# A change to a kernel

A Trainium2 kernel in raw Bass. Each change is traced through the code before it is run; then its result is given, and at the end why.

## The inputs

From the reference program:

~~~python
kernel_name = 'mk_cond_resid_d2_seqx_r8_3fe478'
~~~

The reference program's inputs, by name, type and shape:

~~~text
x: float32 [8, 128, 128]
itok_B_0_8: int32 [8]
itok_B_0_2: int32 [8]
L0_cond_W1: float32 [10, 128, 32]
L0_cond_b1: float32 [10, 32]
L0_cond_W2: float32 [10, 32, 128]
L0_cond_b2: float32 [10, 128]
L0_cond_gamma: float32 [10, 128]
L0_cond_beta: float32 [10, 128]
L1_cond_expert_wi: float32 [4, 128, 512]
L1_cond_expert_wo: float32 [4, 512, 128]
L1_cond_share_wi: float32 [3, 128, 512]
L1_cond_share_wo: float32 [3, 512, 128]
L1_cond_gate_vecs: float32 [3, 4]
L1_cond_gate_w1: float32 [512, 128]
L1_cond_gate_w2: float32 [128, 4]
~~~

## The kernel

This version passes the check below. Lines that stand in the diff are not repeated here, as marked.

~~~python
from contextlib import ExitStack
import concourse.bass as bass
from concourse import mybir
def conditional_residual_mlps(
    nc: bass.Bass,
    x: bass.AP,
    language: bass.AP,
    kind: bass.AP,
    W1: bass.AP,
    b1: bass.AP,
    W2: bass.AP,
    b2: bass.AP,
    gamma: bass.AP,
    beta: bass.AP,
    expert_wi: bass.AP,
    expert_wo: bass.AP,
    share_wi: bass.AP,
    share_wo: bass.AP,
    gate_vecs: bass.AP,
    gate_w1: bass.AP,
    gate_w2: bass.AP,
    out: bass.AP,
):
    f32 = mybir.dt.float32
    f32r = mybir.dt.float32r
    i32 = mybir.dt.int32
    ALU = mybir.AluOpType
    ACT = mybir.ActivationFunctionType
    AX = mybir.AxisListType
    B, S, D = x.shape
    L, _, A = W1.shape
    E, _, F = expert_wi.shape
    SH = share_wi.shape[0]
    T = gate_vecs.shape[0]
    G = SH + 1
    P = 128
    HB = P // A
    NH = B // HB
    HT = HB * S
    FC = F // P
    M = SH + E
    EPS = 1e-5
    assert S == P and D == P and HT == 512 and E == T + 1 and NH == 2 and FC == 4
    ORDER = [[0, 1, 2, 3, 4, 5, 6], [3, 4, 5, 6, 0, 1, 2]]
    RUNS = [(h, m) for h in range(NH) for m in ORDER[h]]
# ... lines 46 to 51 stand in the diff
        def sb(name, shape, dt=f32):
            return ctx.enter_context(nc.sbuf_tensor(name, shape, dt))
        def sem(name):
            return ctx.enter_context(nc.semaphore(name))
        x_in = sb("x_in", [P, B, D])
        lang_p = sb("lang_p", [P, B], i32)
        kind_p = sb("kind_p", [P, B], i32)
        W1s = sb("W1s", [P, B, A])
        W2s = sb("W2s", [P, NH, D])
        b1_l = sb("b1_l", [L, HB, A])
        par_l = sb("par_l", [L, 3, D])
        gv = sb("gv", [P, T, E])
        gw1 = sb("gw1", [P, G, D])
        gw2 = sb("gw2", [P, G])
        w_raw = sb("w_raw", [P, 2, M, F])
        ident = sb("ident", [P, P])
        ones = sb("ones", [P, P])
# ... lines 69 to 92 stand in the diff
        gs = sb("gs", [P, T])
        kind_f = sb("kind_f", [P, B])
        wt = sb("wt", [P, 2, T, B])
        wexp = sb("wexp", [P, E, B])
        gprod = sb("gprod", [P, NH, HB, G])
        gmax = sb("gmax", [P, NH, HB])
        ge = sb("ge", [P, NH, HB, G])
# ... lines 100 to 115 stand in the diff
        s_w1 = [sem(f"s_w1_half{h}") for h in range(NH)]
        s_w2 = [sem(f"s_w2_half{h}") for h in range(NH)]
# ... lines 118 to 131 stand in the diff
        s_h0a = [sem(f"s_h0a{h}") for h in range(NH)]
        s_y = sem("s_y")
        s_xb = sem("s_xb")
# ... lines 135 to 144 stand in the diff
        s_mm1 = sem("s_mm1")
        s_hh = sem("s_hh")
        s_hl = sem("s_hl")
        s_mm2 = sem("s_mm2")
        s_out = sem("s_out")
        s_gvq = sem("s_gvq")
        s_gve = sem("s_gve")
        s_gvp = sem("s_gvp")
        s_wexp = sem("s_wexp")
        s_ga = sem("s_ga")
        s_gp = sem("s_gp")
        s_gl = sem("s_gl")
        s_gd = sem("s_gd")
        s_ge = sem("s_ge")
        s_g = sem("s_g")
        s_comb = sem("s_comb")
        s_ot = sem("s_ot")
        s_o = sem("s_o")
        s_store = sem("s_store")
        s_dve = sem("s_dve")
        s_pool = sem("s_pool")
        def half(h):
            return slice(h * HB, (h + 1) * HB)
        def cols(h):
# ... lines 169 to 174 stand in the diff
        READS[LAST] = HB
        def reads_until(r):
            return sum(READS[:r + 1])
        block = ctx.enter_context(nc.Block())
        @block.sync
        def _(sp):
            sp.dma_start(lang_p[:, :], on_all(language)).then_inc(s_lang, 16)
            sp.dma_start(x_in[:, half(0), :], x[half(0), :, :].rearrange("b s d -> s b d")).then_inc(s_x[0], 16)
            def load_wi(m):
                src = share_wi[m, :, :] if m < SH else expert_wi[m - SH, :, :]
                sp.dma_start(w_raw[:, 0, m, :], src).then_inc(s_wi[m], 16)
            def load_wo(m):
                src = share_wo[m, :, :] if m < SH else expert_wo[m - SH, :, :]
                sp.dma_start(w_raw[:, 1, m, :].rearrange("p (c d) -> p c d", d=D),
                             src.rearrange("(c p) d -> p c d", p=P)).then_inc(s_wo[m], 16)
            def load_adapters(h):
                langs = [sp.value_load(lang_p[0:1, b:b + 1], min_val=0, max_val=L - 1)
                         for b in range(h * HB, (h + 1) * HB)]
                for j, lang in enumerate(langs):
                    sp.dma_start(W1s[:, h * HB + j, :],
                                 W1[bass.ds(lang, 1), :, :].rearrange("l d a -> (l d) a")).then_inc(s_w1[h], 16)
# ... lines 196 to 205 stand in the diff
                load_wi(m)
                load_wo(m)
            sp.dma_start(gw1[:, :, :], gate_w1.rearrange("(i p) d -> p i d", p=P)).then_inc(s_gate, 16)
            sp.dma_start(gw2[:, :], gate_w2).then_inc(s_gate, 16)
            for b in range(B):
                sp.wait_ge(s_o, b + 1)
                sp.dma_start(out[b, :, :], o_sb[:, b, :]).then_inc(s_store, 16)
            sp.wait_ge(s_store, 16 * B)
        @block.gpsimd
        def _(pool):
            chain = [0]
            def link(ins):
                chain[0] += 1
                ins.then_inc(s_pool, 1)
                pool.wait_ge(s_pool, chain[0])
            nc.gpsimd.iota(lang_no[:, :], pattern=[[0, 1]], base=0, channel_multiplier=1,
                           allow_small_or_imprecise_dtypes=True).then_inc(s_langno, 1)
# ... lines 223 to 253 stand in the diff
            link(nc.gpsimd.tensor_copy(kind_f[:, :], kind_p[:, :]))
            pool.wait_ge(s_gvp, 1)
            for k in range(2):
                for t in range(T):
                    dst = wexp[:, E - 1 if k else 0, :] if t == (T - 1) * k else wt[:, k, t, :]
                    link(nc.gpsimd.tensor_scalar(dst, kind_f[:, :], float(t), gq[:, t, t + k:t + k + 1],
                                                 ALU.is_equal, ALU.mult))
            nc.gpsimd.tensor_tensor(wexp[:, 1:E - 1, :], wt[:, 0, 1:T, :], wt[:, 1, 0:T - 1, :],
# ... lines 262 to 295 stand in the diff
                act.wait_ge(s_out, reads_until(r - 1)) if r else None
                nc.scalar.activation(mix[:, 1 + m, cols(h)], acc[r % 2][:, :], ACT.Copy).then_inc(s_out, 1)
# ... lines 298 to 325 stand in the diff
            def link(ins):
# ... lines 327 to 332 stand in the diff
            nc.vector.tensor_scalar(onehot[:, :], lang_f[:, :], lang_no[:, :], None, ALU.is_equal).then_inc(s_onehot, 1)
            def x_transposed(h):
                dve.wait_ge(s_xt, h + 1)
                nc.vector.tensor_copy(xT[:, cols(h)], xt_ps[:, :]).then_inc(s_xtc, 1)
            def adapter_relu(h, js):
                dve.wait_ge(s_h0, h + 1)
                dve.wait_ge(s_zero, 1)
# ... lines 340 to 371 stand in the diff
                nc.vector.tensor_tensor(wl[:, k, m, :], w_raw[:, k, m, :], wh[:, k, m, :].bitcast(f32),
# ... lines 373 to 381 stand in the diff
                dst, src, w = mix[:, 0, seq(b)], acc[r % 2][:, seq(j)], wexp[:, m - SH, b:b + 1]
                if j == 0:
                    dve.wait_ge(s_mm2, (r + 1) * FC)
                    dve.wait_ge(s_out, reads_until(r - 1)) if r else None
                if m == SH:
                    dve.wait_ge(s_wexp, 1)
                    nc.vector.tensor_scalar(dst, src, w, None, ALU.mult).then_inc(s_out, 1)
                else:
                    nc.vector.scalar_tensor_tensor(out=dst, in0=src, scalar=w, in1=dst, op0=ALU.mult,
                                                   op1=ALU.add).then_inc(s_out, 1)
# ... lines 392 to 403 stand in the diff
            def gate_weights(h):
                dve.wait_ge(s_ge, h + 1)
                link(nc.vector.tensor_reduce(gsum[:, h, :], ge[:, h, :, :], AX.X, ALU.add))
                link(nc.vector.reciprocal(grec[:, h, :], gsum[:, h, :]))
# ... lines 408 to 491 stand in the diff
                pe.wait_ge(s_x[h], 16)
                if h:
                    pe.wait_ge(s_xtc, h)
                for j in range(HB):
                    mm = nc.tensor.transpose(xt_ps[:, seq(j)], x_in[:, h * HB + j, :], ident[:, :])
                mm.then_inc(s_xt, 1)
            def adapter_in(h):
                pe.wait_ge(s_xtc, h + 1)
                pe.wait_ge(s_w1[h], 16 * HB)
                if h:
                    pe.wait_ge(s_h0a[h - 1], HB)
                nc.tensor.matmul(w1_ps[:, :], W1s[:, half(h), :], xT[:, cols(h)],
                                 start=True, stop=True).then_inc(s_h0, 1)
            def residual(h):
                if h:
                    pe.wait_ge(s_xtc, NH)
                nc.tensor.matmul(y_ps[h][:, :], ident[:, :], x_in[:, half(h), :], start=True, stop=False,
                                 skip_group_check=True)
                for j in range(HB):
                    nc.tensor.matmul(y_ps[h][:, seq(j)], onehot[:, h * HB + j:h * HB + j + 1].to_broadcast([L, P]),
                                     par_l[:, 0, :], start=False, stop=False, skip_group_check=True)
            def adapter_out(h):
                pe.wait_ge(s_w2[h], 16 * HB)
                pe.wait_ge(s_h0a[h], HB)
                for j in range(HB):
# ... lines 517 to 533 stand in the diff
                if c == 0 and h == 0:
# ... lines 535 to 547 stand in the diff
                nc.tensor.matmul(dst, wh[:, 0, m, w], lo, start=False, stop=True).then_inc(s_mm1, 1)
            def second_product(u):
                r, c = UNITS[u]
                h, m = RUNS[r]
                dst, w = acc[r % 2][:, :], slice(c * P, (c + 1) * P)
# ... lines 553 to 621 stand in the diff
        'L0_cond_beta', 'L1_cond_expert_wi', 'L1_cond_expert_wo', 'L1_cond_share_wi', 'L1_cond_share_wo',
        'L1_cond_gate_vecs', 'L1_cond_gate_w1', 'L1_cond_gate_w2']
def kernel(**inputs):
    import numpy as _np
    import concourse.bacc as _bacc
    from concourse import mybir as _mybir
    from concourse.bass_utils import run_bass_kernel_spmd as _run
    nc = _bacc.Bacc("TRN2", target_bir_lowering=False, num_devices=1)
    arrays, args = {}, []
    for name in _INS:
        a = _np.ascontiguousarray(inputs[name])
        arrays[f"in_{name}_dram"] = a
        args.append(nc.dram_tensor(f"in_{name}_dram", a.shape, _mybir.dt.from_np(a.dtype), kind="ExternalInput").ap())
    shape = inputs['x'].shape
    args.append(nc.dram_tensor("out_0_dram", shape, _mybir.dt.from_np(_np.dtype('float32')),
                               kind="ExternalOutput").ap())
    conditional_residual_mlps(nc, *args)
    r = _run(nc, [arrays], core_ids=[0])
    return r.results[0]["out_0_dram"]
~~~

## The check

Each version is built for the chip and then run in the instruction-level simulator with its race detector on. The run must end, and the outputs must be finite and agree with the reference within bounds. A version can fail by a data race, a semaphore race, a deadlock, NaN or inf, wrong values, a read of memory that it has not written, or a refusal by the build. The simulator fills memory that was never written with NaN and refuses most reads of bytes that still belong to an earlier tile.

## Change 1, to the kernel above

~~~diff
--- before.py
+++ after.py
@@ -46,6 +46,13 @@
     UNITS = [(r, c) for r in range(len(RUNS)) for c in range(FC)]
     LAST = len(RUNS) - 1
     HALF_RUNS = M
+    WARM = 8
+    NBUF = 3
+    AHEAD = NBUF - 1
+    PAIR = 2
+    PAIRS = B // PAIR
+    FIRST = HALF_RUNS * FC + 18
+    RESULTS = [8, 10, 12, 14]
     GATE = 3
     ctx = ExitStack()
     with ctx:
@@ -69,24 +76,27 @@
         lang_no = sb("lang_no", [L, 1])
         lang_f = sb("lang_f", [L, B])
         onehot = sb("onehot", [L, B])
-        b1_c = sb("b1_c", [P, B])
-        par = sb("par", [P, B, 2, D])
+        cols_c = sb("cols_c", [P, 3, B])
+        warm = sb("warm", [P, HT], mybir.dt.bfloat16)
         xT = sb("xT", [P, B * S])
         hbd = sb("hbd", [P, NH, HT])
-        x_beta = sb("x_beta", [P, B, D])
-        yg = sb("yg", [P, B, D])
+        xT_beta = sb("xT_beta", [P, B * S])
+        z = sb("z", [P, B, D])
         stats = sb("stats", [P, B, 6])
         mv = sb("mv", [P, B, 2])
-        minus_half = sb("minus_half", [P, HB])
+        minus_half = sb("minus_half", [P, PAIR])
         ve = sb("ve", [P, B])
         rstd = sb("rstd", [P, B])
-        x1 = sb("x1", [P, B, D])
+        x1T = sb("x1T", [P, B * S])
         x1h = sb("x1h", [P, B * S], f32r)
         x1l = sb("x1l", [P, B * S], f32r)
         wh = sb("wh", [P, 2, M, F], f32r)
         wl = sb("wl", [P, 2, M, F], f32r)
-        hh = sb("hh", [P, 2, HT], f32r)
-        hl = sb("hl", [P, 2, HT], f32r)
+        hh = sb("hh", [P, NBUF, HT], f32r)
+        hl = sb("hl", [P, NBUF, HT], f32r)
+        fh = sb("fh", [P, FC * HB], f32r)
+        fl = sb("fl", [P, FC * HB], f32r)
+        first_out = sb("first_out", [P, HB])
         mix = sb("mix", [P, G, B * S])
         gq = sb("gq", [P, T, E])
         gm = sb("gm", [P, T])
@@ -100,16 +110,24 @@
         gsum = sb("gsum", [P, NH, HB])
         grec = sb("grec", [P, NH, HB])
         g = sb("g", [P, NH, HB, G])
+        prod = sb("prod", [P, G, S])
+        prod2 = sb("prod2", [P, G // 2, S])
+        prod1 = sb("prod1", [P, S])
         comb = sb("comb", [P, B, S])
         o_sb = sb("o_sb", [P, B, D])
         bank = [ctx.enter_context(nc.psum_tensor(f"bank{n}", [P, 512], f32)) for n in range(8)]
-        h_ps = bank[0:2]
-        acc = bank[2:4]
-        xt_ps = bank[4]
-        y_ps = [bank[6], bank[4]]
-        w1_ps = bank[5]
-        x1_ps = bank[7]
-        t_ps = [bank[4], bank[6]]
+        h_ps = bank[0:NBUF]
+        cols_ps = bank[0]
+        acc = bank[3:5]
+        xt_ps = bank[5]
+        w1_ps = bank[6]
+        y_ps = [bank[7], bank[5]]
+        zt_ps = [bank[1:3], [bank[6], bank[5]]]
+        gh_ps = bank[6]
+        gl_ps = bank[7]
+        t_ps = [bank[5], bank[7]]
+        fh_ps = bank[6]
+        fo_ps = bank[7]
         s_lang, s_kind, s_b1in, s_par, s_gv, s_gate = (
             sem(n) for n in ("s_lang", "s_kind", "s_b1in", "s_par", "s_gv", "s_gate"))
         s_x = [sem(f"s_x_half{h}") for h in range(NH)]
@@ -118,14 +136,14 @@
         s_wi = [sem(f"s_wi{m}") for m in range(M)]
         s_wo = [sem(f"s_wo{m}") for m in range(M)]
         s_ident = sem("s_ident")
+        s_gb = sem("s_gb")
         s_ones = sem("s_ones")
         s_langno = sem("s_langno")
         s_zero = sem("s_zero")
         s_onehot = sem("s_onehot")
-        s_b1 = sem("s_b1")
-        s_b1c = sem("s_b1c")
-        s_pb = sem("s_pb")
-        s_pbc = sem("s_pbc")
+        s_warm = sem("s_warm")
+        s_cols = sem("s_cols")
+        s_colsc = sem("s_colsc")
         s_xt = sem("s_xt")
         s_xtc = sem("s_xtc")
         s_h0 = sem("s_h0")
@@ -135,10 +153,11 @@
         s_stat = sem("s_stat")
         s_mv = sem("s_mv")
         s_rstd = sem("s_rstd")
-        s_cent = sem("s_cent")
+        s_z = sem("s_z")
+        s_zt = sem("s_zt")
         s_x1 = sem("s_x1")
-        s_x1t = sem("s_x1t")
         s_x1h = sem("s_x1h")
+        s_fm, s_fh, s_fl, s_fo, s_foc = (sem(n) for n in ("s_fm", "s_fh", "s_fl", "s_fo", "s_foc"))
         s_x1l = sem("s_x1l")
         s_wh = [sem(f"s_wh{m}") for m in range(M)]
         s_wl = [sem(f"s_wl{m}") for m in range(M)]
@@ -169,6 +188,8 @@
             return slice(h * HT, (h + 1) * HT)
         def seq(b):
             return slice(b * S, (b + 1) * S)
+        def pair(n):
+            return slice(n * PAIR * S, (n + 1) * PAIR * S)
         def on_all(row):
             return row.rearrange("(a b) -> a b", a=1).to_broadcast([P, B])
         READS = [1 if m < SH else HB for _, m in RUNS]
@@ -196,10 +217,10 @@
                 for j, lang in enumerate(langs):
                     sp.dma_start(W2s[A * j:A * j + A, h, :],
                                  W2[bass.ds(lang, 1), :, :].rearrange("l a d -> (l a) d")).then_inc(s_w2[h], 16)
+            sp.dma_start(x_in[:, half(1), :], x[half(1), :, :].rearrange("b s d -> s b d")).then_inc(s_x[1], 16)
+            load_wi(0)
             sp.wait_ge(s_lang, 16)
             load_adapters(0)
-            sp.dma_start(x_in[:, half(1), :], x[half(1), :, :].rearrange("b s d -> s b d")).then_inc(s_x[1], 16)
-            load_wi(0)
             load_wo(0)
             load_adapters(1)
             for m in range(1, M):
@@ -223,31 +244,24 @@
             link(nc.gpsimd.memset(ident[:, :], 0.0))
             nc.gpsimd.affine_select(out=ident[:, :], in_=ident[:, :], compare_op=ALU.not_equal, fill=1.0,
                                     base=0, pattern=[[-1, P]], channel_multiplier=1).then_inc(s_ident, 1)
+            pool.dma_start(par_l[:, 1, :], gamma).then_inc(s_gb, 16)
+            pool.dma_start(par_l[:, 2, :], beta).then_inc(s_gb, 16)
             pool.dma_start(gv[:, :, :].rearrange("p t e -> p (t e)"),
                            gate_vecs.rearrange("(o t) e -> o (t e)", o=1).to_broadcast([P, T * E])).then_inc(s_gv, 16)
             pool.dma_start(kind_p[:, :], on_all(kind)).then_inc(s_kind, 16)
-            nc.gpsimd.memset(hbd[:, :, :], 0.0).then_inc(s_zero, 1)
-            nc.gpsimd.memset(ones[:, :], 1.0).then_inc(s_ones, 1)
             link(nc.gpsimd.memset(minus_half[:, :], -0.5))
-            def add_beta(h):
-                pool.wait_ge(s_x[h], 16)
-                pool.wait_ge(s_pbc, HB * (h + 1))
-                nc.gpsimd.tensor_tensor(x_beta[:, half(h), :], x_in[:, half(h), :], par[:, half(h), 1, :],
-                                        ALU.add).then_inc(s_xb, 1)
-            def inverse_deviation(h):
-                pool.wait_ge(s_mv, HB * (h + 1))
-                link(nc.gpsimd.tensor_scalar(ve[:, half(h)], mv[:, half(h), 1], EPS, None, ALU.add))
-                nc.gpsimd.tensor_tensor(rstd[:, half(h)], ve[:, half(h)], minus_half[:, :],
-                                        ALU.pow).then_inc(s_rstd, 1)
+            def inverse_deviation(n):
+                pool.wait_ge(s_mv, PAIR * (n + 1))
+                b = slice(n * PAIR, (n + 1) * PAIR)
+                link(nc.gpsimd.tensor_scalar(ve[:, b], mv[:, b, 1], EPS, None, ALU.add))
+                nc.gpsimd.tensor_tensor(rstd[:, b], ve[:, b], minus_half[:, :], ALU.pow).then_inc(s_rstd, 1)
             def weights_low(m):
                 for k in range(2):
                     pool.wait_ge(s_wh[m], k + 1)
                     nc.gpsimd.tensor_tensor(wl[:, k, m, :], w_raw[:, k, m, :], wh[:, k, m, :].bitcast(f32),
                                             ALU.subtract).then_inc(s_wl[m], 1)
-            add_beta(0)
-            inverse_deviation(0)
-            add_beta(1)
-            inverse_deviation(1)
+            for n in range(PAIRS):
+                inverse_deviation(n)
             weights_low(1)
             weights_low(2)
             pool.wait_ge(s_kind, 16)
@@ -262,34 +276,42 @@
                                     ALU.add).then_inc(s_wexp, 1)
             for m in range(SH, M):
                 weights_low(m)
+            pool.wait_ge(s_g, 1)
+            for b in range(HB):
+                link(nc.gpsimd.tensor_tensor(prod[:, :, :], mix[:, :, seq(b)],
+                                             g[:, 0, b, :].unsqueeze(2).to_broadcast([P, G, S]), ALU.mult))
+                link(nc.gpsimd.tensor_tensor(prod2[:, :, :], prod[:, 0:2, :], prod[:, 2:4, :], ALU.add))
+                link(nc.gpsimd.tensor_tensor(prod1[:, :], prod2[:, 0, :], prod2[:, 1, :], ALU.add))
+                nc.gpsimd.tensor_tensor(comb[:, b, :], prod1[:, :], x1T[:, seq(b)], ALU.add).then_inc(s_comb, 1)
         @block.scalar
         def _(act):
             act.dma_start(b1_l[:, :, :], b1.rearrange("l (r a) -> l r a", r=1).to_broadcast([L, HB, A])).then_inc(s_b1in, 16)
-            for n, v in enumerate((b2, gamma, beta)):
-                act.dma_start(par_l[:, n, :], v).then_inc(s_par, 16)
-            def copy_params(b):
-                act.wait_ge(s_pb, b + 1)
-                nc.scalar.activation(par[:, b, :, :].rearrange("p n d -> p (n d)"), bank[b % 4][:, 0:2 * D],
-                                     ACT.Copy).then_inc(s_pbc, 1)
+            act.dma_start(par_l[:, 0, :], b2).then_inc(s_par, 16)
+            def add_beta(h):
+                act.wait_ge(s_colsc, 1)
+                act.wait_ge(s_xtc, h + 1)
+                for b in range(h * HB, (h + 1) * HB):
+                    nc.scalar.activation(xT_beta[:, seq(b)], xT[:, seq(b)], ACT.Identity,
+                                         bias=cols_c[:, 2, b:b + 1]).then_inc(s_xb, 1)
             def adapter_relu(h, js):
                 act.wait_ge(s_h0, h + 1)
-                act.wait_ge(s_b1c, 1)
+                act.wait_ge(s_colsc, 1)
                 act.wait_ge(s_zero, 1)
                 for j in js:
                     rows = slice(A * j, A * j + A)
                     nc.scalar.activation(hbd[rows, h, seq(j)], w1_ps[rows, seq(j)], ACT.Relu,
-                                         bias=b1_c[rows, h * HB + j:h * HB + j + 1]).then_inc(s_h0a[h], 1)
-            def x1_high(h):
-                act.wait_ge(s_x1t, h + 1)
-                nc.scalar.activation(x1h[:, cols(h)], x1_ps[:, :], ACT.Copy).then_inc(s_x1h, 1)
+                                         bias=cols_c[rows, 0, h * HB + j:h * HB + j + 1]).then_inc(s_h0a[h], 1)
+            def x1_high(n):
+                act.wait_ge(s_x1, n + 1)
+                nc.scalar.activation(x1h[:, pair(n)], x1T[:, pair(n)], ACT.Copy).then_inc(s_x1h, 1)
             def weights_high(m, k):
                 act.wait_ge((s_wi, s_wo)[k][m], 16)
                 nc.scalar.activation(wh[:, k, m, :], w_raw[:, k, m, :], ACT.Copy).then_inc(s_wh[m], 1)
             def hidden_high(u):
                 act.wait_ge(s_mm1, u + 1)
-                if u >= 2:
-                    act.wait_ge(s_mm2, u - 1)
-                nc.scalar.activation(hh[:, u % 2, :], h_ps[u % 2][:, :], ACT.Relu).then_inc(s_hh, 1)
+                if u >= NBUF:
+                    act.wait_ge(s_mm2, u - NBUF + 1)
+                nc.scalar.activation(hh[:, u % NBUF, :], h_ps[u % NBUF][:, :], ACT.Relu).then_inc(s_hh, 1)
             def shared_output(r):
                 h, m = RUNS[r]
                 act.wait_ge(s_mm2, (r + 1) * FC)
@@ -298,28 +320,47 @@
             def gate_exp(h):
                 act.wait_ge(s_gd, h + 1)
                 nc.scalar.activation(ge[:, h, :, :], ge[:, h, :, :], ACT.Exp).then_inc(s_ge, 1)
-            for b in range(HB):
-                copy_params(b)
+            def first_high():
+                act.wait_ge(s_fm, 1)
+                nc.scalar.activation(fh[:, :], fh_ps[:, 0:FC * HB], ACT.Relu).then_inc(s_fh, 1)
+            def first_output():
+                act.wait_ge(s_fo, 1)
+                nc.scalar.activation(first_out[:, :], fo_ps[:, 0:HB], ACT.Copy).then_inc(s_foc, 1)
+            def result(b):
+                act.wait_ge(s_ot, b + 1)
+                nc.scalar.activation(o_sb[:, b, :], t_ps[b % 2][:, 0:S], ACT.Copy).then_inc(s_o, 1)
+            weights_high(0, 0)
+            add_beta(0)
+            adapter_relu(0, (0, 1))
             act.wait_ge(s_gvq, 1)
             nc.scalar.activation(gq[:, :, :], gq[:, :, :], ACT.Exp).then_inc(s_gve, 1)
-            adapter_relu(0, (0, 1))
-            for b in range(HB, B):
-                copy_params(b)
-            weights_high(0, 0)
+            weights_high(0, 1)
+            add_beta(1)
             adapter_relu(1, range(HB))
-            weights_high(0, 1)
             x1_high(0)
+            x1_high(1)
             for u, (r, c) in enumerate(UNITS):
                 hidden_high(u)
-                if u == 2:
-                    x1_high(1)
+                if u == 3:
+                    x1_high(2)
+                if u == 4:
+                    x1_high(3)
                 if r < M - 1 and c in (0, 1):
                     weights_high(r + 1, c)
-                if c == 0 and r and RUNS[r - 1][1] < SH:
+                if c == 2 and r and RUNS[r - 1][1] < SH:
                     shared_output(r - 1)
-                if u == HALF_RUNS * FC + GATE + 1:
+                v = u - HALF_RUNS * FC - GATE
+                if v == 4:
                     gate_exp(0)
+                if v - AHEAD in RESULTS:
+                    result(RESULTS.index(v - AHEAD))
+                if u == FIRST + 2:
+                    first_high()
+                if u == FIRST + 5:
+                    first_output()
             gate_exp(1)
+            for b in range(HB, B):
+                result(b)
         @block.vector
         def _(dve):
             chain = [0]
@@ -327,6 +368,9 @@
                 chain[0] += 1
                 ins.then_inc(s_dve, 1)
                 dve.wait_ge(s_dve, chain[0])
+            nc.vector.memset(warm[:, :], 0.0).then_inc(s_warm, 1)
+            nc.vector.memset(hbd[:, :, :], 0.0).then_inc(s_zero, 1)
+            nc.vector.memset(ones[:, :], 1.0).then_inc(s_ones, 1)
             dve.wait_ge(s_lang, 16)
             link(nc.vector.tensor_copy(lang_f[:, :], lang_p[0:L, :]))
             dve.wait_ge(s_langno, 1)
@@ -340,32 +384,36 @@
                 for j in js:
                     rows = slice(A * j, A * j + A)
                     nc.vector.tensor_scalar(hbd[rows, h, seq(j)], w1_ps[rows, seq(j)],
-                                            b1_c[rows, h * HB + j:h * HB + j + 1], 0.0, ALU.add,
+                                            cols_c[rows, 0, h * HB + j:h * HB + j + 1], 0.0, ALU.add,
                                             ALU.max).then_inc(s_h0a[h], 1)
             def norm_stats(h):
                 dve.wait_ge(s_y, h + 1)
-                for j in range(HB):
-                    nc.vector.bn_stats(stats[:, h * HB + j, :], y_ps[h][:, seq(j)]).then_inc(s_stat, 1)
-                for b in range(h * HB, (h + 1) * HB):
-                    dve.wait_ge(s_stat, b + 1)
-                    nc.vector.bn_aggr(mv[:, b, :], stats[:, b, :]).then_inc(s_mv, 1)
-                for j in range(HB):
-                    b = h * HB + j
+                for n in range(2 * h, 2 * h + 2):
+                    for b in range(n * PAIR, (n + 1) * PAIR):
+                        nc.vector.bn_stats(stats[:, b, :], y_ps[h][:, seq(b - h * HB)]).then_inc(s_stat, 1)
+                    for b in range(n * PAIR, (n + 1) * PAIR):
+                        dve.wait_ge(s_stat, b + 1)
+                        nc.vector.bn_aggr(mv[:, b, :], stats[:, b, :]).then_inc(s_mv, 1)
+            def norm_apply(n):
+                h = n // 2
+                dve.wait_ge(s_rstd, n + 1)
+                for b in range(n * PAIR, (n + 1) * PAIR):
                     dve.wait_ge(s_mv, b + 1)
-                    dve.wait_ge(s_pbc, b + 1)
-                    nc.vector.scalar_tensor_tensor(out=yg[:, b, :], in0=y_ps[h][:, seq(j)], scalar=mv[:, b, 0:1],
-                                                   in1=par[:, b, 0, :], op0=ALU.subtract,
-                                                   op1=ALU.mult).then_inc(s_cent, 1)
-            def norm_apply(h):
-                dve.wait_ge(s_rstd, h + 1)
-                dve.wait_ge(s_xb, h + 1)
-                for b in range(h * HB, (h + 1) * HB):
-                    dve.wait_ge(s_cent, b + 1)
-                    nc.vector.scalar_tensor_tensor(out=x1[:, b, :], in0=yg[:, b, :], scalar=rstd[:, b:b + 1],
-                                                   in1=x_beta[:, b, :], op0=ALU.mult, op1=ALU.add).then_inc(s_x1, 1)
-            def x1_low(h):
-                dve.wait_ge(s_x1h, h + 1)
-                nc.vector.tensor_tensor(x1l[:, cols(h)], x1_ps[:, :], x1h[:, cols(h)].bitcast(f32),
+                    nc.vector.tensor_scalar(z[:, b, :], y_ps[h][:, seq(b - h * HB)], mv[:, b, 0:1], rstd[:, b:b + 1],
+                                            ALU.subtract, ALU.mult).then_inc(s_z, 1)
+            def x1_transposed(n):
+                h, k = divmod(n, 2)
+                dve.wait_ge(s_zt, n + 1)
+                dve.wait_ge(s_xb, PAIR * (n + 1))
+                for i in range(PAIR):
+                    b = n * PAIR + i
+                    ins = nc.vector.scalar_tensor_tensor(out=x1T[:, seq(b)], in0=zt_ps[h][k][:, seq(i)],
+                                                         scalar=cols_c[:, 1, b:b + 1], in1=xT_beta[:, seq(b)],
+                                                         op0=ALU.mult, op1=ALU.add)
+                ins.then_inc(s_x1, 1)
+            def x1_low(n):
+                dve.wait_ge(s_x1h, n + 1)
+                nc.vector.tensor_tensor(x1l[:, pair(n)], x1T[:, pair(n)], x1h[:, pair(n)].bitcast(f32),
                                         ALU.subtract).then_inc(s_x1l, 1)
             def weights_low(m, k):
                 dve.wait_ge(s_wh[m], k + 1)
@@ -373,9 +421,14 @@
                                         ALU.subtract).then_inc(s_wl[m], 1)
             def hidden_low(u):
                 dve.wait_ge(s_hh, u + 1)
-                nc.vector.scalar_tensor_tensor(out=hl[:, u % 2, :], in0=h_ps[u % 2][:, :], scalar=0.0,
-                                               in1=hh[:, u % 2, :].bitcast(f32), op0=ALU.max,
+                nc.vector.scalar_tensor_tensor(out=hl[:, u % NBUF, :], in0=h_ps[u % NBUF][:, :], scalar=0.0,
+                                               in1=hh[:, u % NBUF, :].bitcast(f32), op0=ALU.max,
                                                op1=ALU.subtract).then_inc(s_hl, 1)
+            def first_low():
+                dve.wait_ge(s_fh, 1)
+                nc.vector.scalar_tensor_tensor(out=fl[:, :], in0=fh_ps[:, 0:FC * HB], scalar=0.0,
+                                               in1=fh[:, :].bitcast(f32), op0=ALU.max,
+                                               op1=ALU.subtract).then_inc(s_fl, 1)
             def expert_output(r, j):
                 h, m = RUNS[r]
                 b = h * HB + j
@@ -392,12 +445,12 @@
             def gate_products(h):
                 dve.wait_ge(s_ga, h + 1)
                 nc.vector.scalar_tensor_tensor(out=gprod[:, h, :, :],
-                                               in0=w1_ps[:, 0:HB].unsqueeze(2).to_broadcast([P, HB, G]), scalar=0.0,
+                                               in0=gh_ps[:, 0:HB].unsqueeze(2).to_broadcast([P, HB, G]), scalar=0.0,
                                                in1=gw2[:, :].unsqueeze(1).to_broadcast([P, HB, G]), op0=ALU.max,
                                                op1=ALU.mult).then_inc(s_gp, 1)
             def gate_shift(h):
                 dve.wait_ge(s_gl, h + 1)
-                logits = x1_ps[:, 0:HB * G].rearrange("p (b g) -> p b g", g=G)
+                logits = gl_ps[:, 0:HB * G].rearrange("p (b g) -> p b g", g=G)
                 link(nc.vector.tensor_reduce(gmax[:, h, :], logits, AX.X, ALU.max))
                 nc.vector.tensor_tensor(ge[:, h, :, :], logits, gmax[:, h, :].unsqueeze(2).to_broadcast([P, HB, G]),
                                         ALU.subtract).then_inc(s_gd, 1)
@@ -408,84 +461,77 @@
                 nc.vector.tensor_tensor(g[:, h, :, :], ge[:, h, :, :], grec[:, h, :].unsqueeze(2).to_broadcast([P, HB, G]),
                                         ALU.mult).then_inc(s_g, 1)
                 dve.wait_ge(s_g, h + 1)
-            def mixture(b, from_psum=None):
-                h, j = divmod(b, HB)
-                w = g[:, h, j, :]
-                dst = comb[:, b, :]
-                link(nc.vector.tensor_scalar(dst, mix[:, 0, seq(b)], w[:, 0:1], None, ALU.mult))
-                for i in range(1, G):
-                    ins = nc.vector.scalar_tensor_tensor(out=dst, in0=mix[:, i, seq(b)], scalar=w[:, i:i + 1], in1=dst,
-                                                         op0=ALU.mult, op1=ALU.add)
-                    if i < G - 1:
-                        link(ins)
-                ins.then_inc(s_comb, 1)
-            def result(b):
-                dve.wait_ge(s_ot, b + 1)
-                nc.vector.tensor_tensor(o_sb[:, b, :], t_ps[b % 2][:, 0:S], x1[:, b, :], ALU.add).then_inc(s_o, 1)
+            def mixture_term(i, bs, src=None):
+                for b in bs:
+                    h, j = divmod(b, HB)
+                    ins = nc.vector.scalar_tensor_tensor(
+                        out=comb[:, b, :], in0=mix[:, i, seq(b)] if src is None else src[:, seq(j)],
+                        scalar=g[:, h, j, i:i + 1], in1=comb[:, b, :] if i else x1T[:, seq(b)],
+                        op0=ALU.mult, op1=ALU.add)
+                    if i == G - 1:
+                        ins.then_inc(s_comb, 1)
+                if i < G - 1:
+                    link(ins)
+            dve.wait_ge(s_xt, 1)
             x_transposed(0)
-            dve.wait_ge(s_b1, 1)
-            nc.vector.tensor_copy(b1_c[:, :], x1_ps[:, 0:B]).then_inc(s_b1c, 1)
-            dve.wait_ge(s_b1c, 1)
+            dve.wait_ge(s_cols, 1)
+            nc.vector.tensor_copy(cols_c[:, :, :].rearrange("p n b -> p (n b)"), cols_ps[:, 0:3 * B]).then_inc(s_colsc, 1)
+            x_transposed(1)
+            dve.wait_ge(s_colsc, 1)
+            adapter_relu(0, (2, 3))
             dve.wait_ge(s_gv, 16)
             link(nc.vector.tensor_scalar(gv[:, :, :], gv[:, :, :], 10.0, None, ALU.mult))
             link(nc.vector.tensor_reduce(gm[:, :], gv[:, :, :], AX.X, ALU.max))
             nc.vector.tensor_tensor(gq[:, :, :], gv[:, :, :], gm[:, :].unsqueeze(2).to_broadcast([P, T, E]),
                                     ALU.subtract).then_inc(s_gvq, 1)
-            adapter_relu(0, (2, 3))
-            x_transposed(1)
             norm_stats(0)
+            weights_low(0, 0)
             norm_apply(0)
-            weights_low(0, 0)
+            norm_apply(1)
+            x1_transposed(0)
+            x1_transposed(1)
             x1_low(0)
+            x1_low(1)
             weights_low(0, 1)
+            norm_stats(1)
             for u, (r, c) in enumerate(UNITS):
                 hidden_low(u)
                 if u == 0:
-                    norm_stats(1)
-                if u == 1:
-                    norm_apply(1)
+                    norm_apply(2)
+                    norm_apply(3)
+                if u == 2:
+                    x1_transposed(2)
                 if u == 3:
-                    x1_low(1)
+                    x1_transposed(3)
                 if u == 4:
+                    x1_low(2)
+                if u == 5:
+                    x1_low(3)
+                if u == 6:
                     dve.wait_ge(s_gve, 1)
                     link(nc.vector.tensor_reduce(gs[:, :], gq[:, :, :], AX.X, ALU.add))
                     link(nc.vector.reciprocal(gm[:, :], gs[:, :]))
                     nc.vector.tensor_tensor(gq[:, :, :], gq[:, :, :], gm[:, :].unsqueeze(2).to_broadcast([P, T, E]),
                                             ALU.mult).then_inc(s_gvp, 1)
-                if r and RUNS[r - 1][1] >= SH and c in (0, 1):
-                    for j in (2 * c, 2 * c + 1):
+                if r and RUNS[r - 1][1] >= SH and c in (1, 2):
+                    for j in (2 * c - 2, 2 * c - 1):
                         expert_output(r - 1, j)
                 v = u - HALF_RUNS * FC - GATE
-                if v == 0:
+                if v == 2:
                     gate_products(0)
-                if v == 1:
+                if v == 3:
                     gate_shift(0)
-                if v == 2:
+                if v == 5:
                     gate_weights(0)
-                if 3 <= v < 3 + HB:
-                    mixture(v - 3)
-                if 5 <= v < 5 + HB:
-                    result(v - 5)
-            dve.wait_ge(s_mm2, len(UNITS))
-            nc.vector.tensor_copy(mix[:, G - 1, cols(1)][:, 0:HT:S], acc[LAST % 2][:, 0:HT:S]).then_inc(s_out, HB)
+                if u == FIRST + 2:
+                    first_low()
             gate_products(1)
             gate_shift(1)
             gate_weights(1)
-            for b in range(HB, B):
-                h, j = divmod(b, HB)
-                w = g[:, h, j, :]
-                dst = comb[:, b, :]
-                link(nc.vector.tensor_scalar(dst, mix[:, 0, seq(b)], w[:, 0:1], None, ALU.mult))
-                for i in range(1, G):
-                    src = mix[:, i, seq(b)] if i < G - 1 else acc[LAST % 2][:, seq(j)]
-                    ins = nc.vector.scalar_tensor_tensor(out=dst, in0=src, scalar=w[:, i:i + 1], in1=dst,
-                                                         op0=ALU.mult, op1=ALU.add)
-                    if i < G - 1:
-                        link(ins)
-                ins.then_inc(s_comb, 1)
-                if b > HB:
-                    result(b - 1)
-            result(B - 1)
+            for i in range(G - 1):
+                mixture_term(i, range(HB, B))
+            dve.wait_ge(s_mm2, len(UNITS))
+            mixture_term(G - 1, range(HB, B), acc[LAST % 2])
         @block.tensor
         def _(pe):
             def transpose_x(h):
@@ -517,17 +563,14 @@
                     mm = nc.tensor.matmul(y_ps[h][:, seq(j)], hbd[:, h, seq(j)], W2s[:, h, :],
                                           start=False, stop=(j == HB - 1), skip_group_check=True)
                 mm.then_inc(s_y, 1)
-            def params(b):
-                if b >= 4:
-                    pe.wait_ge(s_pbc, b - 3)
-                nc.tensor.matmul(bank[b % 4][:, 0:2 * D], onehot[:, b:b + 1].to_broadcast([L, P]),
-                                 par_l[:, 1:3, :].rearrange("l n d -> l (n d)"), start=True, stop=True).then_inc(s_pb, 1)
-            def transpose_x1(h):
-                pe.wait_ge(s_x1l, h) if h else pe.wait_ge(s_b1c, 1)
-                for j in range(HB):
-                    pe.wait_ge(s_x1, h * HB + j + 1)
-                    mm = nc.tensor.transpose(x1_ps[:, seq(j)], x1[:, h * HB + j, :], ident[:, :])
-                mm.then_inc(s_x1t, 1)
+            def transpose_z(n):
+                h, k = divmod(n, 2)
+                pe.wait_ge(s_z, PAIR * (n + 1))
+                if n == 2:
+                    pe.wait_ge(s_h0a[1], HB)
+                for i in range(PAIR):
+                    mm = nc.tensor.transpose(zt_ps[h][k][:, seq(i)], z[:, n * PAIR + i, :], ident[:, :])
+                mm.then_inc(s_zt, 1)
             def first_product(u):
                 r, c = UNITS[u]
                 h, m = RUNS[r]
@@ -535,13 +578,11 @@
                     pe.wait_ge(s_wh[m], 2)
                     pe.wait_ge(s_wl[m], 2)
                 if c == 0 and r == h * HALF_RUNS:
-                    pe.wait_ge(s_x1h, h + 1)
-                    pe.wait_ge(s_x1l, h + 1)
-                if u < 2:
-                    pe.wait_ge(s_pbc, B)
-                else:
-                    pe.wait_ge(s_hl, u - 1)
-                dst, w = h_ps[u % 2][:, :], slice(c * P, (c + 1) * P)
+                    pe.wait_ge(s_x1h, 2 * (h + 1))
+                    pe.wait_ge(s_x1l, 2 * (h + 1))
+                if u >= NBUF:
+                    pe.wait_ge(s_hl, u - NBUF + 1)
+                dst, w = h_ps[u % NBUF][:, :], slice(c * P, (c + 1) * P)
                 hi, lo = x1h[:, cols(h)], x1l[:, cols(h)]
                 nc.tensor.matmul(dst, wh[:, 0, m, w], hi, start=True, stop=False)
                 nc.tensor.matmul(dst, wl[:, 0, m, w], hi, start=False, stop=False)
@@ -553,69 +594,97 @@
                 pe.wait_ge(s_hh, u + 1)
                 if c == 0 and r >= 2:
                     pe.wait_ge(s_out, reads_until(r - 2))
-                nc.tensor.matmul(dst, wh[:, 1, m, w], hh[:, u % 2, :], start=(c == 0), stop=False)
-                nc.tensor.matmul(dst, wl[:, 1, m, w], hh[:, u % 2, :], start=False, stop=False)
+                nc.tensor.matmul(dst, wh[:, 1, m, w], hh[:, u % NBUF, :], start=(c == 0), stop=False)
+                nc.tensor.matmul(dst, wl[:, 1, m, w], hh[:, u % NBUF, :], start=False, stop=False)
                 pe.wait_ge(s_hl, u + 1)
-                nc.tensor.matmul(dst, wh[:, 1, m, w], hl[:, u % 2, :], start=False,
+                nc.tensor.matmul(dst, wh[:, 1, m, w], hl[:, u % NBUF, :], start=False,
                                  stop=(c == FC - 1)).then_inc(s_mm2, 1)
-            def gate_hidden(h, terms, first, last):
-                for i in terms:
-                    mm = nc.tensor.matmul(w1_ps[:, 0:HB], gw1[:, i, :], mix[:, i, cols(h)][:, 0:HT:S],
-                                          start=first and i == terms[0], stop=last and i == terms[-1])
-                if last:
-                    mm.then_inc(s_ga, 1)
+            def first_tokens_in():
+                h, m = RUNS[LAST]
+                hi, lo = (v[:, cols(h)][:, 0:HT:S] for v in (x1h, x1l))
+                for c in range(FC):
+                    dst, w = fh_ps[:, c * HB:(c + 1) * HB], slice(c * P, (c + 1) * P)
+                    nc.tensor.matmul(dst, wh[:, 0, m, w], hi, start=True, stop=False)
+                    nc.tensor.matmul(dst, wl[:, 0, m, w], hi, start=False, stop=False)
+                    mm = nc.tensor.matmul(dst, wh[:, 0, m, w], lo, start=False, stop=True)
+                mm.then_inc(s_fm, 1)
+            def first_tokens_out():
+                h, m = RUNS[LAST]
+                pe.wait_ge(s_fl, 1)
+                pe.wait_ge(s_o, HB)
+                for c in range(FC):
+                    n, w = slice(c * HB, (c + 1) * HB), slice(c * P, (c + 1) * P)
+                    nc.tensor.matmul(fo_ps[:, 0:HB], wh[:, 1, m, w], fh[:, n], start=(c == 0), stop=False)
+                    nc.tensor.matmul(fo_ps[:, 0:HB], wl[:, 1, m, w], fh[:, n], start=False, stop=False)
+                    mm = nc.tensor.matmul(fo_ps[:, 0:HB], wh[:, 1, m, w], fl[:, n], start=False, stop=(c == FC - 1))
+                mm.then_inc(s_fo, 1)
+            def gate_hidden(h):
+                for i in range(G):
+                    v = first_out[:, :] if h and i == G - 1 else mix[:, i, cols(h)][:, 0:HT:S]
+                    mm = nc.tensor.matmul(gh_ps[:, 0:HB], gw1[:, i, :], v, start=(i == 0), stop=(i == G - 1))
+                mm.then_inc(s_ga, 1)
             def gate_logits(h):
                 pe.wait_ge(s_gp, h + 1)
-                nc.tensor.matmul(x1_ps[:, 0:HB * G], ones[:, :], gprod[:, h, :, :].rearrange("p b g -> p (b g)"),
+                nc.tensor.matmul(gl_ps[:, 0:HB * G], ones[:, :], gprod[:, h, :, :].rearrange("p b g -> p (b g)"),
                                  start=True, stop=True).then_inc(s_gl, 1)
             def transpose_result(b):
                 pe.wait_ge(s_comb, b + 1)
                 if b >= 2:
                     pe.wait_ge(s_o, b - 1)
                 nc.tensor.transpose(t_ps[b % 2][:, 0:S], comb[:, b, :], ident[:, :]).then_inc(s_ot, 1)
+            pe.wait_ge(s_warm, 1)
+            for _ in range(WARM):
+                nc.tensor.matmul(bank[0][:, :], warm[:, 0:P], warm[:, :], start=True, stop=True)
             pe.wait_ge(s_ident, 1)
             transpose_x(0)
             pe.wait_ge(s_onehot, 1)
             pe.wait_ge(s_b1in, 16)
-            nc.tensor.matmul(x1_ps[:, 0:B], b1_l[:, :, :].rearrange("l r a -> l (r a)"), onehot[:, :],
-                             start=True, stop=True).then_inc(s_b1, 1)
-            pe.wait_ge(s_par, 48)
+            nc.tensor.matmul(cols_ps[:, 0:B], b1_l[:, :, :].rearrange("l r a -> l (r a)"), onehot[:, :],
+                             start=True, stop=True)
+            pe.wait_ge(s_gb, 32)
+            for n in (1, 2):
+                mm = nc.tensor.matmul(cols_ps[:, n * B:(n + 1) * B], par_l[:, n, :], onehot[:, :],
+                                      start=True, stop=True)
+            mm.then_inc(s_cols, 1)
+            transpose_x(1)
+            pe.wait_ge(s_par, 16)
             residual(0)
-            for b in range(HB):
-                params(b)
             adapter_in(0)
-            transpose_x(1)
+            residual(1)
             adapter_out(0)
-            for b in range(HB, B):
-                params(b)
             adapter_in(1)
-            residual(1)
+            transpose_z(0)
+            transpose_z(1)
             adapter_out(1)
-            transpose_x1(0)
-            first_product(0)
+            for u in range(AHEAD):
+                first_product(u)
             for u, (r, c) in enumerate(UNITS):
-                if u + 1 < len(UNITS):
-                    first_product(u + 1)
+                if u + AHEAD < len(UNITS):
+                    first_product(u + AHEAD)
                 second_product(u)
-                if u == 2:
-                    transpose_x1(1)
+                if u == 1:
+                    transpose_z(2)
+                    transpose_z(3)
                 v = u - HALF_RUNS * FC - GATE
                 if v == 0:
                     pe.wait_ge(s_gate, 32)
                     pe.wait_ge(s_ones, 1)
                     pe.wait_ge(s_out, reads_until(HALF_RUNS - 1))
-                    gate_hidden(0, range(G), True, True)
+                    gate_hidden(0)
                 if v == 1:
                     gate_logits(0)
-                if 4 <= v < 4 + HB:
-                    transpose_result(v - 4)
+                if v in RESULTS:
+                    transpose_result(RESULTS.index(v))
+                if u == FIRST:
+                    first_tokens_in()
+                if u == FIRST + 3:
+                    first_tokens_out()
+                if u == LAST * FC + 1:
+                    pe.wait_ge(s_foc, 1)
+                    pe.wait_ge(s_out, reads_until(LAST - 1))
+                    gate_hidden(1)
                 if u == LAST * FC + 2:
-                    pe.wait_ge(s_gp, 1)
-                    pe.wait_ge(s_out, reads_until(LAST - 1))
-                    gate_hidden(1, range(G - 1), True, False)
-            pe.wait_ge(s_out, reads_until(LAST))
-            gate_hidden(1, range(G - 1, G), False, True)
-            gate_logits(1)
+                    gate_logits(1)
             for b in range(HB, B):
                 transpose_result(b)
 _INS = ['x', 'itok_B_0_8', 'itok_B_0_2', 'L0_cond_W1', 'L0_cond_b1', 'L0_cond_W2', 'L0_cond_b2', 'L0_cond_gamma',
~~~

### Trace

1. The diff in order.
 - Constants: WARM, NBUF=3, AHEAD=2, PAIR=2, FIRST=28+18=46, RESULTS.
 - SBUF: `cols_c` replaces `b1_c`/`par`; `z`, `x1T`, `xT_beta` replace `yg`, `x1`, `x_beta`; three `hh`/`hl` slots; new `warm`, `fh`, `fl`, `first_out`, `prod*`.
 - PSUM: `h_ps` banks 0-2, `acc` 3-4, bank 5 = xt/y1/zt/t0, bank 6 = w1/zt/gh/fh, bank 7 = y0/gl/t1/fo.
 - Semaphores: `s_gb`, `s_cols`, `s_colsc`, `s_z`, `s_zt`, `s_f*`.
 - Sync: x half 1 and `load_wi(0)` move ahead of the language wait.
 - Pool: gamma/beta DMAs, paired deviation, first-half mixture.
 - ACT: beta add, paired x1_high, results, first-token steps.
 - DVE: memsets, transposed normalisation, second-half mixture.
 - PE: warm matmuls, transposes of z, lookahead of two, first-token products.

2. Sizes: T+1=E; `prod[:, 2:4, :]` makes G=4, so SH=3, E=4, M=7. There are 14 runs and 56 units. SBUF: w_raw, wh and wl take 3*28 KiB; mix 16; hh+hl 12; x1h+x1l 8; x_in, xT, hbd, xT_beta, z, x1T, comb, o_sb about 32; the rest is small. The total is near 165 KiB, well below 208.

3. Does bank 0 survive its three uses? The warm matmuls read `warm` after `s_warm`, and their output is never read. The three `cols_ps` groups use columns 0-7, 8-15 and 16-23, each a single start/stop matmul. A later start clears bits, not data. `b1_l` has s_b1in, gamma/beta wait `s_gb` 32, both DMAs in full. DVE copies 24 columns under `s_cols`. `first_product(0)` rewrites bank 0 only after `s_x1h` 2, which follows `s_x1`, which follows the copy on DVE.

4. Prologue progress. DVE: x_transposed(0), cols copy, x_transposed(1), relu (2,3). PE: transpose_x(0), cols, transpose_x(1) with `s_xtc` 1, residual(0), adapter_in(0), residual(1) with `s_xtc` 2, adapter_out(0). DVE gets `s_xt` 2 before PE needs `s_h0a`. ACT: weights_high(0,0), add_beta(0), relu (0,1). Those two relu halves use w1_ps rows in different 32-row quadrants, so ACT and DVE do not collide. `s_h0a[0]` reaches 4 and adapter_out(0) proceeds. hbd zeros are on DVE; ACT waits `s_zero`.

5. Normalisation: norm_stats(0) gives `s_mv` 4; Pool takes 2, then 4, and writes rstd pairs. `norm_apply(0)` waits `s_rstd` 1. transpose_z(0) waits `s_z` 2 and writes bank 1, transpose_z(1) bank 2. x1_transposed(0) waits `s_zt` 1 and `s_xb` 2, and ACT has already done add_beta(0). Scalars are column 1 gamma and column 2 beta, per partition of D, correct in transposed layout. DVE's norm_stats(1) waits `s_y` 2: adapter_out(1) needs `s_h0a[1]` 4, and ACT does relu(1) before x1_high(0)... x1_high needs nothing later. No cycle.

6. Does `s_x1`, incremented only by the second operation of a pair, cover the first? VectorE is strict FIFO according to the Trainium skill on PSUM, so a later engine instruction's completion follows the earlier one's. The same question applies to `mixture_term`, where four operations precede one `link`; the skill's stale-read warning concerns a reader without a semaphore, and here the reader waits on a later completion.

7. Second-half z: PE at u=1 issues transpose_z(2) into bank 6 after `s_h0a[1]` 4, closing w1_ps reads. transpose_z(3) into bank 5 waits `s_z` 8, so all y_ps[1] reads are over. DVE u=2 and u=3 read them; ACT u=3, 4 take `s_x1` 3, 4; DVE x1_low(2), (3) at u=4, 5. hidden_high(3) needs first_product(3), issued by PE at u=1. Acyclic. `first_product(28)` waits `s_x1h` 4 and `s_x1l` 4.

8. Ring of three: first_product(3) waits `s_hl` 1, so bank 0 is free. hidden_high(3) waits `s_mm2` 1, freeing hh[0] and, via `s_hh`, hl[0]. Middle, u=30: `s_hl` 28, `s_mm2` 28. Last, u=55: issued at PE u=53, needs `s_hl` 53. All attainable. Banks 1 and 2 are free of z before first_product(0) passes.

9. First gate: PE u=31 waits `s_out` 19 (3*1+4*4). DVE's expert_output(6) runs at u=29, 30, reachable with first_product(30) issued at u=28. PE u=32 then waits `s_gp` 1, which DVE gives at u=33. hidden_low(33) needs first_product(33), issued at u=31, and expert_output(7) needs `s_mm2` 32, already issued. No deadlock. gate_shift at u=34 has first_product(34) from u=32.

10. Pool mixture waits `s_g` 1, downstream of the `s_out` 19 wait, so mix half 0 is complete. `prod`, `prod2`, `prod1` are linked. The unlinked comb addition reads prod1; the next prod1 write is two linked steps later, and each core handles its own partitions in order. `s_comb` takes 4 from Pool, then 4 from DVE. Can DVE meet a Pool wait? DVE's come after `s_mm2` 56, beyond PE's u=45 wait for 4. No.

11. Results: PE at u=39, 41, 43, 45; ACT at u=41, 43, 45, 47. transpose_result(1) overwrites gl_ps bank 7 after comb, hence after gate_shift(0). b=2 waits `s_o` 1, b=3 waits 2.

12. First tokens: at u=46 PE writes fh_ps bank 6; gh reads ended at `s_gp` 1. Four 3-term groups run one after another in one bank, so no open group loses bits. ACT u=48 and DVE u=48 split it in series through `s_fh`. PE u=49 waits `s_fl` and `s_o` 4, given at ACT u=47, which frees bank 7. RUNS[13] is (1, 2); weight set 2 is loaded, and mix index 3 matches. ACT u=51 copies under `s_fo`; first_product(51) came at PE u=49 beforehand.

13. Second gate: PE u=53 waits `s_foc` and `s_out` 37. Run 12's shared_output is at ACT u=54: hidden_high(54) needs first_product(54), issued at u=52, and `s_mm2` 52. Satisfied. PE u=54 waits `s_gp` 2, given after DVE's hidden_low(55), whose first_product(55) was at u=53 and `s_mm2` 53 is done. No cycle. gl_ps reuses bank 7 after `s_foc`.

14. Ending: terms 0-2 read mix after the `s_out` 37 chain; term 3 reads acc[1] after `s_mm2` 56. Nobody now waits for reads_until(LAST), so its removed increment is not missed. Transposes 4-7 use alternating banks with `s_o` guards, and x1T is already inside comb. Legality: Pool touches SBUF only; DVE and ACT PSUM operands are one tensor each. The f32r moving operands of 4 strided columns are new; the Trainium skill does not say anything against them.

15. Forecast: no fault was found. The riskiest access is fo_ps on bank 7 beside result(3), closed by `pe.wait_ge(s_o, HB)`; the tight wait at u=53 closes because first_product(54) is already issued. Residual doubt lies in f32r with 4 columns and single-increment groups. A pass is expected.

Verdict before the run: it passes the check (chance of passing: 82 in 100).

### Result

The version passed the check.

## Why change 1 passed

A near version deadlocked:

~~~text
DeadlockException: Deadlock detected!
simulate(): machine quiescent with 20 timeline(s) still parked — deadlock:
  core 0 I-193: parked on SemWait { wait: SyncWait { sync_type: semaphore, id: 186, ant_name: Some("s_o"), wait_mode: sem_ge_imm, wait_value: Some(1), wait_reg: None }, receive_overhead_ns: 0 }
  core 0 I-232: parked on SemWait { wait: SyncWait { sync_type: semaphore, id: 156, ant_name: Some("s_wh1"), wait_mode: sem_ge_imm, wait_value: Some(1), wait_reg: None }, receive_overhead_ns: 35 }
  core 0 I-350: parked on SemWait { wait: SyncWait { sync_type: semaphore, id: 147, ant_name: Some("s_x1"), wait_mode: sem_ge_imm, wait_value: Some(3), wait_reg: None }, receive_overhead_ns: 8 }
[cut]
~~~

From that version to this one (the hunks that bear on the fault; 6 others are left out):

~~~diff
--- before.py
+++ after.py
@@ -261,9 +261,7 @@
                     nc.gpsimd.tensor_tensor(wl[:, k, m, :], w_raw[:, k, m, :], wh[:, k, m, :].bitcast(f32),
                                             ALU.subtract).then_inc(s_wl[m], 1)
-            inverse_deviation(0)
-            inverse_deviation(1)
+            for n in range(PAIRS):
+                inverse_deviation(n)
             weights_low(1)
-            inverse_deviation(2)
-            inverse_deviation(3)
             weights_low(2)
             pool.wait_ge(s_kind, 16)
@@ -344,7 +342,7 @@
             for u, (r, c) in enumerate(UNITS):
                 hidden_high(u)
-                if u == 0:
+                if u == 3:
                     x1_high(2)
-                if u == 1:
+                if u == 4:
                     x1_high(3)
                 if r < M - 1 and c in (0, 1):
~~~

The easiest place to break is the second half's normalisation, spread over ACT, DVE, Pool and PE, each of which runs its code in order. ACT's `x1_high(2)` waits for `s_x1` 3, given by DVE's `x1_transposed(2)`. Here DVE runs it at u = 2, after `hidden_low(2)`, and ACT waits only under `if u == 3:`, after `hidden_high(3)`; the fourth pair follows the same pattern at 3 and 4. Pool finishes all four deviations before `weights_low(1)`.

The near version put `x1_high(2)` at u = 0. ACT stopped there (I-350, `s_x1` 3) before both `weights_high(1, 0)` and `hidden_high(1)`. Pool was likely I-232: `weights_low(1)` wants `s_wh1` 1 and stands before `inverse_deviation(2)`, so DVE's `norm_apply(2)` never gets `s_rstd` 3. That closes one loop.

The near version's DVE placement is not printed. If `x1_transposed(2)` stood behind `hidden_low(1)` there, as it does here at u = 2, the same ACT placement made a second loop, because `hidden_low(1)` needs `hidden_high(1)`. Reordering Pool alone would then leave that loop, and moving the ACT wait would open both (neither was run separately). I-193, `s_o` 1, is the store queue waiting for a result, a consequence. The rule comes from the code: a wait must not precede, on its own engine, work that its producer needs.

The trace in hindsight. The forecast was right. Step 7 decided it: it sets "DVE u=2 and u=3" against "ACT u=3, 4" and finds the order acyclic, which closes the loop through `hidden_high`. It did not follow the Pool side: step 5 stops at `s_mv` and `s_rstd` for the first half, and no step sets `weights_low(1)` against `inverse_deviation(2)`. The order `for n in range(PAIRS):` before `weights_low(1)` closes that. Step 6 rests on an inference from FIFO queues to completion order, and step 14 on the skill's silence about four strided f32r columns. The simulator raised no objection to either; the chip remains open.

To carry over. When a stage is interleaved into in-order engine loops, list for each new wait what its own engine issues afterwards, and check through every engine on the producer's path, Pool included, that the producer needs none of it.
